# Reordered tail schedule of the routing and shared-FFN phases, with the shared output sums split into their own plan events

A Trainium2 kernel in raw Bass, reviewed for correctness before it was run.

## The reference

~~~python
import numpy as np
import jax
import jax.numpy as jnp
def _softmax(x, axis=-1):
    return jax.nn.softmax(x, axis=axis)
def _gelu(x):
    return jax.nn.gelu(x, approximate=True)
def _silu(x):
    return jax.nn.silu(x)
def _sigmoid(x):
    return jax.nn.sigmoid(x)
def _layernorm(x, axis=-1, eps=1e-05):
    m = jnp.mean(x, axis=axis, keepdims=True)
    v = jnp.var(x, axis=axis, keepdims=True)
    return (x - m) / jnp.sqrt(v + eps)
def _scatter_add(tgt, idx, src, axis=0):
    return tgt.at[idx].add(src)
def _segment_sum(src, seg, n):
    return jax.ops.segment_sum(src, seg, n)
kernel_name = 'mk_xattn_ffn_d1_seqx_r4_d366f7'
def setup_inputs(seed: int=0):
    np.random.seed(seed)
    _w = jnp.asarray
    def _rec_inputs():
        import jax
        import jax.numpy as jnp
        _rk = jax.random.key(seed)
        x = 0.002226 + 0.9996 * jax.random.normal(jax.random.fold_in(_rk, 1), (2, 1024, 256), jnp.float32)
        _lenS = 1024 - jax.random.randint(jax.random.fold_in(_rk, 7), (2,), 0, max(1, 1024 // 4) + 1, jnp.int32)
        _lenS2 = 77 - jax.random.randint(jax.random.fold_in(_rk, 8), (2,), 0, max(1, 77 // 4) + 1, jnp.int32)
        _ctx_1024P = jax.random.normal(jax.random.fold_in(_rk, 11), (2, 16, 256), jnp.float32)
        _ctx_1024c = jax.random.dirichlet(jax.random.fold_in(_rk, 511), 0.3 * jnp.ones((16,), jnp.float32), (2, 77))
        _ctx_1024t = jnp.einsum('bsk,bkd->bsd', _ctx_1024c, _ctx_1024P)
        _ctx_1024t = _ctx_1024t * jax.lax.rsqrt(jnp.mean(jnp.square(_ctx_1024t)) + 1e-12) * 0.953939
        ctx_1024 = -0.000125008 + 0.999885 * (_ctx_1024t + 0.3 * jax.random.normal(jax.random.fold_in(_rk, 611), (2, 77, 256), jnp.float32))
        return (x, ctx_1024)
    x, ctx_1024 = _rec_inputs()
    def _L0_xattn_setup():
        import jax, jax.numpy as jnp
        import numpy as np
        EPS = 1e-05
        def layer_norm(x, g, b):
            mu = jnp.mean(x, axis=-1, keepdims=True)
            var = jnp.var(x, axis=-1, keepdims=True)
            return (x - mu) * jax.lax.rsqrt(var + EPS) * g + b
        key = jax.random.key(seed)
        ks = jax.random.split(key, 8)
        dim, heads, dim_head = (256, 16, 64)
        inner = heads * dim_head
        b, n, m = (8, 1024, 64)
        s = dim ** (-0.5)
        return {'x': jax.random.normal(ks[0], (b, n, dim), jnp.float32), 'latents': jax.random.normal(ks[1], (b, m, dim), jnp.float32), 'ln_m_g': jnp.ones((dim,), jnp.float32), 'ln_m_b': jnp.zeros((dim,), jnp.float32), 'ln_l_g': jnp.ones((dim,), jnp.float32), 'ln_l_b': jnp.zeros((dim,), jnp.float32), 'Wq': jax.random.normal(ks[2], (dim, inner), jnp.float32) * s, 'Wkv': jax.random.normal(ks[3], (dim, 2 * inner), jnp.float32) * s, 'Wout': jax.random.normal(ks[4], (inner, dim), jnp.float32) * s}
    _L0_xattn_all = _L0_xattn_setup()
    _L0_xattn_in = {k: v for k, v in _L0_xattn_all.items() if k in ('ln_m_g', 'ln_m_b', 'ln_l_g', 'ln_l_b', 'Wq', 'Wkv', 'Wout')}
    del _L0_xattn_all
    def _L0_ffn_setup():
        import jax, jax.numpy as jnp
        import numpy as np
        B, S, D = (2, 512, 256)
        E, G, K = (32, 8, 4)
        H, SH = (512, 512)
        CAP_FACTOR = 1.25
        def _l2norm(v):
            n = jnp.linalg.norm(v, axis=-1, keepdims=True)
            return v / jnp.maximum(n, 1e-12)
        key = jax.random.key(seed)
        ks = jax.random.split(key, 10)
        x = jax.random.normal(ks[0], (B, S, D), jnp.float32)
        group_centroids = jax.random.normal(ks[1], (G, D), jnp.float32) * 0.02
        expert_centroids = jax.random.normal(ks[2], (E, D), jnp.float32) * 0.02
        bias = jnp.zeros((E,), jnp.float32)
        sd_in = 1.0 / np.sqrt(D).astype(np.float32)
        sd_h = 1.0 / np.sqrt(H).astype(np.float32)
        wg = jax.random.normal(ks[3], (E, D, H), jnp.float32) * sd_in
        wu = jax.random.normal(ks[4], (E, D, H), jnp.float32) * sd_in
        wd = jax.random.normal(ks[5], (E, H, D), jnp.float32) * sd_h
        sg = jax.random.normal(ks[6], (D, SH), jnp.float32) * sd_in
        su = jax.random.normal(ks[7], (D, SH), jnp.float32) * sd_in
        sd_w = jax.random.normal(ks[8], (SH, D), jnp.float32) * sd_h
        return dict(x=x, group_centroids=group_centroids, expert_centroids=expert_centroids, bias=bias, wg=wg, wu=wu, wd=wd, sg=sg, su=su, sd=sd_w)
    _L0_ffn_all = _L0_ffn_setup()
    _L0_ffn_in = {k: v for k, v in _L0_ffn_all.items() if k in ('group_centroids', 'expert_centroids', 'bias', 'wg', 'wu', 'wd', 'sg', 'su', 'sd')}
    del _L0_ffn_all
    return {'x': x, 'ctx_1024': ctx_1024, 'L0_xattn_ln_m_g': _L0_xattn_in['ln_m_g'], 'L0_xattn_ln_m_b': _L0_xattn_in['ln_m_b'], 'L0_xattn_ln_l_g': _L0_xattn_in['ln_l_g'], 'L0_xattn_ln_l_b': _L0_xattn_in['ln_l_b'], 'L0_xattn_Wq': _L0_xattn_in['Wq'], 'L0_xattn_Wkv': _L0_xattn_in['Wkv'], 'L0_xattn_Wout': _L0_xattn_in['Wout'], 'L0_ffn_group_centroids': _L0_ffn_in['group_centroids'], 'L0_ffn_expert_centroids': _L0_ffn_in['expert_centroids'], 'L0_ffn_bias': _L0_ffn_in['bias'], 'L0_ffn_wg': _L0_ffn_in['wg'], 'L0_ffn_wu': _L0_ffn_in['wu'], 'L0_ffn_wd': _L0_ffn_in['wd'], 'L0_ffn_sg': _L0_ffn_in['sg'], 'L0_ffn_su': _L0_ffn_in['su'], 'L0_ffn_sd': _L0_ffn_in['sd']}
def reference(x, ctx_1024, L0_xattn_ln_m_g, L0_xattn_ln_m_b, L0_xattn_ln_l_g, L0_xattn_ln_l_b, L0_xattn_Wq, L0_xattn_Wkv, L0_xattn_Wout, L0_ffn_group_centroids, L0_ffn_expert_centroids, L0_ffn_bias, L0_ffn_wg, L0_ffn_wu, L0_ffn_wd, L0_ffn_sg, L0_ffn_su, L0_ffn_sd):
    import jax
    import jax.numpy as jnp
    def _L0_xattn_ref(x, latents, ln_m_g, ln_m_b, ln_l_g, ln_l_b, Wq, Wkv, Wout):
        import jax, jax.numpy as jnp
        import numpy as np
        EPS = 1e-05
        def layer_norm(x, g, b):
            mu = jnp.mean(x, axis=-1, keepdims=True)
            var = jnp.var(x, axis=-1, keepdims=True)
            return (x - mu) * jax.lax.rsqrt(var + EPS) * g + b
        heads, dim_head = (16, 64)
        scale = dim_head ** (-0.5)
        x = layer_norm(x, ln_m_g, ln_m_b)
        lat = layer_norm(latents, ln_l_g, ln_l_b)
        b, m, _ = lat.shape
        q = lat @ Wq
        kv_input = jnp.concatenate([x, lat], axis=1)
        kv = kv_input @ Wkv
        k, v = jnp.split(kv, 2, axis=-1)
        def split_heads(t):
            return t.reshape(t.shape[0], t.shape[1], heads, dim_head).transpose(0, 2, 1, 3)
        q, k, v = (split_heads(q), split_heads(k), split_heads(v))
        dots = jnp.einsum('bhid,bhjd->bhij', q, k) * scale
        attn = jax.nn.softmax(dots, axis=-1)
        out = jnp.einsum('bhij,bhjd->bhid', attn, v)
        out = out.transpose(0, 2, 1, 3).reshape(b, m, heads * dim_head)
        return out @ Wout
    def _L0_ffn_ref(x, group_centroids, expert_centroids, bias, wg, wu, wd, sg, su, sd):
        import jax, jax.numpy as jnp
        import numpy as np
        B, S, D = (2, 512, 256)
        E, G, K = (32, 8, 4)
        H, SH = (512, 512)
        CAP_FACTOR = 1.25
        def _l2norm(v):
            n = jnp.linalg.norm(v, axis=-1, keepdims=True)
            return v / jnp.maximum(n, 1e-12)
        b, s, d = x.shape
        xf = x.reshape(-1, d)
        N = xf.shape[0]
        shared = jax.nn.silu(xf @ sg) * (xf @ su) @ sd
        xn = _l2norm(xf)
        group_scores = xn @ _l2norm(group_centroids).T
        n_top_groups = max(1, G // 2)
        _, top_group_idx = jax.lax.top_k(group_scores, n_top_groups)
        expert_scores = xn @ _l2norm(expert_centroids).T + bias
        expert_to_group = jnp.arange(E) // (E // G)
        sel = jnp.zeros((N, G), xf.dtype).at[jnp.arange(N)[:, None], top_group_idx].set(1.0)
        group_mask = sel[:, expert_to_group]
        masked = expert_scores * group_mask + (1.0 - group_mask) * -1000000000.0
        top_scores, top_idx = jax.lax.top_k(masked, K)
        gates = jax.nn.softmax(top_scores, axis=-1)
        capacity = max(1, int(N / E * K * CAP_FACTOR))
        flat_e = top_idx.reshape(-1)
        flat_g = gates.reshape(-1)
        tok = jnp.repeat(jnp.arange(N), K)
        onehot = jax.nn.one_hot(flat_e, E, dtype=jnp.int32)
        pos = jnp.cumsum(onehot, axis=0)[jnp.arange(N * K), flat_e] - 1
        keep = pos < capacity
        e_s = jnp.where(keep, flat_e, E)
        p_s = jnp.where(keep, pos, 0)
        buf = jnp.zeros((E + 1, capacity, d), xf.dtype).at[e_s, p_s].set(xf[tok])[:E]
        h = jax.nn.silu(jnp.einsum('ecd,edh->ech', buf, wg)) * jnp.einsum('ecd,edh->ech', buf, wu)
        out_e = jnp.einsum('ech,ehd->ecd', h, wd)
        gathered = out_e[flat_e, jnp.minimum(pos, capacity - 1)]
        contrib = gathered * (flat_g * keep.astype(xf.dtype))[:, None]
        routed = jnp.zeros_like(xf).at[tok].add(contrib)
        return (shared + routed).reshape(b, s, d)
    x = x + _L0_xattn_ref(ctx_1024, _layernorm(x, axis=-1), L0_xattn_ln_m_g, L0_xattn_ln_m_b, L0_xattn_ln_l_g, L0_xattn_ln_l_b, L0_xattn_Wq, L0_xattn_Wkv, L0_xattn_Wout)
    x = x + _L0_ffn_ref(_layernorm(x, axis=-1), L0_ffn_group_centroids, L0_ffn_expert_centroids, L0_ffn_bias, L0_ffn_wg, L0_ffn_wu, L0_ffn_wd, L0_ffn_sg, L0_ffn_su, L0_ffn_sd)
    return x
_drawn_inputs = setup_inputs
def setup_inputs(seed=0):
    import zlib
    import numpy as np
    out = dict(_drawn_inputs(seed))
    spreads = {'L0_xattn_ln_m_g': (1.0, 0.2),
     'L0_xattn_ln_m_b': (0.0, 0.1),
     'L0_xattn_ln_l_g': (1.0, 0.2),
     'L0_xattn_ln_l_b': (0.0, 0.1),
     'L0_ffn_bias': (0.0, 0.1)}
    factors = {}
    for name, (base, spread) in spreads.items():
        noise = np.random.default_rng([zlib.crc32(name.encode()), seed]).standard_normal(out[name].shape)
        drawn = base * np.exp(spread * noise) if base else spread * noise
        out[name] = jnp.asarray(drawn.astype(out[name].dtype))
    for name, factor in factors.items():
        out[name] = (out[name] * factor).astype(out[name].dtype)
    return out
~~~

## The kernel before

This version passed the check below.

Parts that the change does not touch are left out, as marked.

~~~python
from contextlib import ExitStack
import concourse.bass as bass
from concourse import mybir
F32 = mybir.dt.float32
F32R = mybir.dt.float32r
I32 = mybir.dt.int32
U32 = mybir.dt.uint32
ALU = mybir.AluOpType
ACT = mybir.ActivationFunctionType
AX = mybir.AxisListType
P = 128
class Chain:
    def __init__(self, eng, sem):
        self.eng, self.sem, self.n = eng, sem, 0
    def done(self, ins):
        self.n += 1
        ins.then_inc(self.sem, 1)
    def wait(self):
        self.eng.wait_ge(self.sem, self.n)
QUADS = 4
KEY_TILES = 9
TURNS = 8
TURNS_B = TURNS // 2
GROUPS = 4
GT = 4
LAST_D = QUADS - 1
LAST_T = TURNS - 1
FILLS = 5
SCATTERS = GT * 4
WPIECES = 3
HIDS = 4
NCHUNKS = 4
KEY_PIECES = 3
def turn_slots():
    slots = []
    for d in range(QUADS):
# ... lines 37 to 90 left out
        for h in range(2):
            for kt in range(KEY_TILES):
                slots.append([own("st", d, h, kt)] + ([own("add", d, h, kt)] if kt else []) + after.get((h, kt), []))
    return slots
def extra_events():
    extra = {}
# ... lines 97 to 113 left out
    for i in range(4):
# ... lines 115 to 117 left out
        d(7 + 2 * i, ("zl", i))
    a(16, ("stat_a", 0))
    b(16, ("stat_b", 0))
    a(17, ("stat_a", 1))
    b(17, ("stat_b", 1))
    put(17, 1, 7, "end", ("root", 0), ("root", 1))
    a(18, ("norm_a", 0))
    b(18, ("norm_b", 0))
    d(18, ("norm_c", 0))
    ring(19, ("turned", 0, 0))
    a(19, ("low", 0, 0))
    b(19, ("norm_a", 1))
    d(19, ("norm_b", 1))
    ring_early(20, ("turned", 0, 1))
    c(20, ("low", 0, 1))
    ring(20, ("score", 0))
    a(20, ("scored", 0), ("top", 0))
    b(20, ("mask_a", 0))
    d(20, ("mask_b", 0))
    a(21, ("best_a", 0))
    b(21, ("best_b", 0))
    d(21, ("norm_c", 1))
    put(22, 0, 4, "end", ("gexp", 0))
    c(22, ("hot_a", 0))
    a(22, ("hot_b", 0))
    b(22, ("hot_c", 0))
    d(22, ("gates", 0))
    ring(23, ("pos", 0))
    a(23, ("places_a", 0))
    b(23, ("places_b", 0))
    ring_early(24, ("turned", 1, 0))
    c(24, ("low", 1, 0))
    ring(24, ("turned", 1, 1))
    a(24, ("low", 1, 1))
    ring(25, ("score", 1))
    a(25, ("scored", 1), ("top", 1))
    b(25, ("mask_a", 1))
    d(25, ("mask_b", 1))
    c(26, ("best_a", 1))
    a(26, ("best_b", 1), ("hot_a", 1))
    b(26, ("hot_b", 1))
    d(26, ("hot_c", 1))
    put(26, 1, 4, "end", ("gexp", 1))
    ring(27, ("pos", 1))
    a(27, ("places_a", 1))
    b(27, ("gates", 1))
    d(27, ("places_b", 1))
    spots = [(0, 2), (0, 7), (1, 2), (1, 7)]
    for i in range(SCATTERS):
        put(24 + i // 4, *spots[i % 4], "end", ("scat", 0, i))
        put(28 + i // 4, *spots[i % 4], "end", ("scat", 1, i))
    put(30, 0, 6, "end", ("wload", 0))
    put(30, 1, 3, "end", ("ws", 0))
    d(30, ("wl", 0))
    put(31, 0, 0, "end", ("wload", 1))
    put(31, 0, 5, "end", ("ws", 1))
    put(31, 1, 1, "end", ("wl", 1))
    put(31, 1, 5, "end", ("stat_a", 2))
    put(31, 1, 6, "end", ("stat_b", 2), ("wload", 2))
    put(31, 1, 8, "end", ("root", 2))
    return extra
def whole_plan():
    before = [("w", 0), ("kv", 0), ("zn",), ("k", 0, 0), ("kv", 1), ("hi", "k", 0, 0, (0, 1)), ("k", 0, 1),
              ("lo", "k", 0, 0), ("hi", "k", 0, 1, (0, 1)), ("q", 0, 0), ("zc",), ("lo", "k", 0, 1), ("k", 0, 2),
              ("hi", "q", 0, 0, (0, 1)), ("hi", "q", 0, 0, (2, 3)), ("hi", "k", 0, 2, (0, 1)), ("lo", "q", 0, 0),
              ("lo", "k", 0, 2), ("max", 0, 0, 0), ("v", 0, 0), ("bstat", 0), ("v", 0, 1), ("broot", 0),
              ("max", 0, 0, 1), ("bstat", 1), ("v", 0, 2), ("broot", 1), ("max", 0, 0, 2), ("max", 0, 0, 3),
              ("row", 0, 0)]
    plan = [(ev, 0) for ev in before]
    slots, extra = turn_slots(), extra_events()
    ahead = [ev for slot in slots for ev, back in slot if back == -1]
    assert set(ahead) <= set(before), set(ahead) - set(before)
    for T in range(TURNS):
        for slot in slots:
            more = extra.get((T,) + slot[0][0][1:], [])
            for n, (ev, back) in enumerate(slot):
                place = "row" if ev[0] == "row" else "mid" if n == len(slot) - 1 else None
                plan += [(new, T) for at, new in more if at == place]
                late = (ev, T - back) == (("out", LAST_D - 1, 1), LAST_T)
                if 0 <= T - back < TURNS and not late:
                    plan.append((ev, T - back))
                    if (ev, T - back) == (("out", LAST_D - 1, 0), LAST_T):
                        plan.append((("out", LAST_D - 1, 1), LAST_T))
                elif T == 0 and ev[0] == "out":
                    plan.append((("cen", ev[2]), 0))
            plan += [(new, T) for at, new in more if at == "end"]
    end = [ev for slot in slots for ev, back in slot if back == 1]
    assert [ev[0] for ev in end] == ["av"] * 3 + ["sum", "norm", "out", "out"]
    scats = [[("scat", g, i) for i in range(SCATTERS)] for g in range(GROUPS)]
    av, total, norm, outs = end[:3], end[3], end[4], end[5:]
    def hidden(c, ht):
        return [("up", c, ht), ("silu", c, ht)] + ([("high", c, ht - 1)] if ht else []) + \
               [("hid", c, ht)] + ([("lowh", c, ht - 1)] if ht else [])
    def last(c):
        return [("high", c, HIDS - 1), ("lowh", c, HIDS - 1)] + \
               ([("up", c + 1, 0), ("silu", c + 1, 0), ("hid", c + 1, 0)] if c < NCHUNKS - 1 else []) + \
               [("down", c), ("accout", c)]
    tail = av + [("up", 0, 0), ("norm_a", 2), ("norm_b", 2), total, ("silu", 0, 0), ("hid", 0, 0), ("up", 0, 1),
                 ("turned", 2, 0), ("turned", 2, 1), norm, ("silu", 0, 1), ("low", 2, 0), ("low", 2, 1), ("norm_c", 2),
                 ("hid", 0, 1), ("up", 0, 2), ("score", 2)] + outs
    tail += [("silu", 0, 2), ("high", 0, 0), ("lowh", 0, 0), ("scored", 2), ("hid", 0, 2), ("ws", 2), ("wl", 2),
             ("stat_a", 3), ("stat_b", 3), ("up", 0, 3), ("root", 3), ("high", 0, 1), ("lowh", 0, 1), ("top", 2),
             ("silu", 0, 3), ("high", 0, 2), ("lowh", 0, 2), ("hid", 0, 3), ("mask_a", 2), ("mask_b", 2),
             ("high", 0, 3), ("lowh", 0, 3), ("best_a", 2), ("best_b", 2), ("up", 1, 0), ("down", 0), ("accout", 0),
             ("norm_a", 3), ("norm_b", 3), ("silu", 1, 0), ("hid", 1, 0), ("turned", 3, 0), ("turned", 3, 1),
             ("hot_a", 2), ("up", 1, 1), ("hot_b", 2), ("hot_c", 2), ("low", 3, 0), ("low", 3, 1), ("gexp", 2),
             ("norm_c", 3), ("silu", 1, 1), ("high", 1, 0), ("hid", 1, 1), ("lowh", 1, 0), ("score", 3), ("pos", 2),
             ("up", 1, 2), ("gates", 2), ("places_a", 2), ("places_b", 2)] + scats[2]
    tail += [("silu", 1, 2), ("high", 1, 1), ("hid", 1, 2), ("lowh", 1, 1), ("up", 1, 3), ("scored", 3), ("top", 3),
             ("silu", 1, 3), ("high", 1, 2), ("hid", 1, 3), ("lowh", 1, 2), ("mask_a", 3), ("mask_b", 3),
             ("best_a", 3), ("best_b", 3)] + last(1) + [("hot_a", 3), ("hot_b", 3), ("hot_c", 3), ("gexp", 3)]
    tail += hidden(2, 1) + [("pos", 3), ("gates", 3), ("places_a", 3), ("places_b", 3)] + scats[3]
    tail += hidden(2, 2) + hidden(2, 3) + last(2)
    for ht in range(HIDS):
        tail += (hidden(3, ht) if ht else []) + ([("ws1", ht)] if ht < WPIECES else [])
    tail += last(3)[:-1] + [("feed",), ("erow", 0), ("erow", 1)] + last(3)[-1:]
    return plan + [(ev, LAST_T) for ev in tail]
ROUTE_KINDS = ("turned", "score", "pos")
JOB_KINDS = ("k", "q", "v", "row", "sum", "out", "cen", "zt", "erow") + ROUTE_KINDS
def xattn_moe(nc, x, ctx_in, ln_m_g, ln_m_b, ln_l_g, ln_l_b, Wq, Wkv, Wout, group_c, expert_c, e_bias,
              wg, wu, wd, sg, su, sd, out):
    B, S, D = x.shape
    CT = ctx_in.shape[1]
    INNER = Wq.shape[1]
    DH = 64
    H = INNER // DH
    HP = H // 2
    DT = D // P
    QT_N = S // P
    NT = B * QT_N
    NTOK = B * S
    KEYS = S + CT
    KT_N = QT_N + 1
    G, E = group_c.shape[0], expert_c.shape[0]
    TOPG, TOPK = G // 2, 4
    PER_G = E // G
    HID = wg.shape[2]
    HT = HID // P
    CAP = max(1, int(NTOK / E * TOPK * 1.25))
    CAP_TILES = [(c, min(P, CAP - c)) for c in range(0, CAP, P)]
    CTL = len(CAP_TILES)
    SLOTS = E * CAP
    RW = D + 16
    TOK, GATES, IDS = D, D + 1, D + 1 + TOPK
    EPS = 1e-5
    GE = G + E
    FP = 64
    FJ = CAP // FP
    GTOK = GT * P
    PLAN = whole_plan()
    SCORES = [ev for ev, T in PLAN if ev[0] == "st" and T == 0]
    JOB, HI_N = {}, {}
    ROUTE_RING = 1 << 20
    jobs, route_jobs = 0, 0
    for ev, T in PLAN:
        if ev[0] in ROUTE_KINDS and ev[1] >= GROUPS // 2:
            JOB[ev, T] = ROUTE_RING + route_jobs
            route_jobs += 1
        elif ev[0] in JOB_KINDS:
            JOB[ev, T] = jobs
            jobs += 1
        if ev[0] == "down":
            for i in range(4):
                JOB["y", ev[1], i] = jobs
                jobs += 1
        if ev[0] == "hi" and ev[4][-1] == (1 if ev[1] == "k" else 3):
            HI_N[ev[1:4], T] = len(HI_N) + 1
    TURNED_IN = [T for ev, T in PLAN if ev[0] == "turned" and ev[2] == DT - 1]
    J_EXPERT = JOB[("erow", 0), LAST_T]
# ... lines 287 to 289 left out
    NCHUNK = NTOK // 512
    O_T = QUADS
    MAX_T = O_T * 8
    PIECE = -(-(KEYS - 1) // KEY_PIECES) // 2 * 2
    PIECE_W = KEYS - (KEY_PIECES - 1) * PIECE
    assert PIECE_W >= PIECE and PIECE_W % 2 == 1 and PIECE_W < 512
    ST_T = O_T * 2 * KT_N
    ADD_T = O_T * 2 * (KT_N - 1)
    xslots = nc.dram_tensor("x_slots", [SLOTS + NTOK * TOPK, RW], F32, kind="Internal").ap()
    acc = nc.dram_tensor("acc_rows", [NTOK + CAP, D], F32, kind="Internal").ap()
    acc_halves = acc.rearrange("t (h d) -> (t h) d", h=2)
    assert CAP_TILES[-1][1] * 2 == P and D == 2 * P
    with ExitStack() as stack:
        def sb(name, shape, dt=F32):
            return stack.enter_context(nc.sbuf_tensor(name, shape, dt))
        def sem(name):
            return stack.enter_context(nc.semaphore(name))
        x_sb = sb("x_sb", [P, NT, D])
        spare = sb("spare", [P, 2 * 512])
        ctx_sb = spare[0:CT, 0:B * D].rearrange("p (t d) -> p t d", t=B)
# ... lines 310 to 313 left out
        W = DT * HID
        R_KV = 2 * DT * B * KEYS
        R_PAIR = 4 * (KEYS + 1)
        R_REST = 2 * R_PAIR + 4 * S + 2 * DT * 2 * P + 2 * P
        arena_r = sb("arena_r", [P, R_KV + R_REST], F32R)
        R_VALS = 2 * KT_N * 512
        arena = sb("arena", [P, R_VALS + 2 * KT_N * P + DT * 3 * P + 6 * 512])
        def carver(mem, start=0):
            at = [start]
            def carve(words, pattern=None, **dims):
                at[0] += words
                part = mem[:, at[0] - words:at[0]]
                return part.rearrange(pattern, **dims) if pattern else part
            return carve
        carve = carver(arena_r)
        kvT_hi, kvT_lo = (carve(DT * B * KEYS, "p (k n) -> p k n", k=DT) for _ in range(2))
# ... lines 330 to 341 left out
        R_SUM = R_VALS + 2 * KT_N * P + DT * 3 * P + 2 * 512
# ... lines 343 to 357 left out
        xg, y_sb = ([carve(CTL * n, "p (c n) -> p c n", c=CTL) for _ in range(2)] for n in (RW, D))
        silu = [carve(512) for _ in range(2)]
        assert 6 * W + 2 * CTL * (RW + D) + 2 * 512 <= R_VALS + KT_N * P
        shared_raw = [arena[:, R_VALS:R_VALS + W]]
# ... lines 362 to 364 left out
        def gate_up(pieces, i):
            return pieces[i].rearrange("p (k n) -> p k n", k=DT)
        def down_of(piece):
            return piece.rearrange("p (k n) -> p k n", k=HT)
        h_row = [kvT[:, g % 2, g // 2 * KEYS:g // 2 * KEYS + GT * RW].rearrange("p (t d) -> p t d", t=GT)
                 for g in range(GROUPS)]
# ... lines 371 to 417 left out
        ROWK = [slice(0, DH), slice(DH, P)]
        OTHER = [slice(DH, P), slice(0, DH)]
        MROW = [slice(DH, DH + 4), slice(0, 4)]
        K2ROWS = [DH + 4, P]
        ps_m = stack.enter_context(nc.psum_tensor("ps_m", [P, 3, 512], F32))
        ps_st = stack.enter_context(nc.psum_tensor("ps_st", [P, 2, 512], F32))
        ps_o = stack.enter_context(nc.psum_tensor("ps_o", [P, 512], F32))
        ps_t = [stack.enter_context(nc.psum_tensor(f"ps_t{i}", [P, 512], F32)) for i in range(2)]
# ... lines 426 to 465 left out
        def add_of(T, d, h, kt):
            return T * ADD_T + (d * 2 + h) * (KT_N - 1) + kt
        def bank_of(j):
            return route_bank[j % 2] if j >= ROUTE_RING else ps_t[j % 2][:, :]
        def free_of(j):
            return (route_free if j >= ROUTE_RING else job_free)[j % 2]
        def ready_of(j):
            return (route_ready if j >= ROUTE_RING else job_ready)[j % 2]
        def bank_free(eng, j, more=0):
            eng.wait_ge(free_of(j), j % ROUTE_RING // 2 + 1 + more)
        def job_done(eng, j, more=0):
            eng.wait_ge(free_of(j), j % ROUTE_RING // 2 + 2 + more)
        def job_filled(eng, j, more=0):
            eng.wait_ge(ready_of(j), j % ROUTE_RING // 2 + 1 + more)
        def pair_of(T, pp):
# ... lines 481 to 483 left out
        def _(sp):
# ... lines 485 to 499 left out
            load_pair(0)
            sp.dma_start(x_sb[:, QT_N:NT, :], x[1].rearrange("(t p) d -> p t d", p=P)).then_inc(x_in[2], 16)
            sp.dma_start(wout_sb[:, :, :], Wout.rearrange("(h p) n -> p h n", p=P)).then_inc(wout_in, 16)
            spare_rows = xslots[0:SLOTS, :].rearrange("(e j p) d -> j p e d", e=E, p=FP)
# ... lines 504 to 520 left out
            for n, (ev, T) in enumerate(PLAN):
# ... lines 522 to 531 left out
                if ev[0] == "fill":
                    j = ev[1]
                    sp.wait_ge(fill_ready, j + 1)
                    sp.dma_start(acc[NTOK + j * FP:NTOK + (j + 1) * FP, :], fill[:, j % 2, 0:D]).then_inc(init_out, 16)
                    sp.dma_start(spare_rows[j], fill[:, j % 2, :].unsqueeze(1).broadcast_to([FP, E, RW]))\
                        .then_inc(init_out, 16)
# ... lines 538 to 555 left out
                if ev[0] == "accout":
# ... lines 557 to 559 left out
                    sp.dma_start(acc[c * 512:(c + 1) * 512, :].rearrange("(t p) d -> p t d", p=P),
                                 x_sb[:, c * 4:c * 4 + 4, :]).then_inc(acc_in, 16)
            def feed(par, turn, weights):
                e = turn * 2 + par
# ... lines 564 to 578 left out
            for b in range(B):
                sp.dma_start(out[b], acc[b * S:(b + 1) * S, :]).then_inc(final_out, 16)
            sp.wait_ge(final_out, 16 * B)
        @block.gpsimd
        def _(pool):
# ... lines 584 to 628 left out
            for ev, T in PLAN:
# ... lines 630 to 641 left out
                if kind == "add":
# ... lines 643 to 648 left out
                    pool.tensor_tensor(total, probsT[0:rows, h, 0, :] if kt == 1 else total, probsT[0:rows, h, kt, :],
                                       ALU.add).then_inc(added, 1)
                if kind == "norm":
                    job_done(pool, JOB[("sum", ev[1]), T])
# ... lines 653 to 674 left out
            pool.wait_ge(acc_in, 16 * NCHUNK)
            def add(par, turn):
                e = turn * 2 + par
                pool.wait_ge(ysb_ready, e * CTL + CTL + 2)
# ... lines 679 to 691 left out
        def _(pe):
# ... lines 693 to 706 left out
            pe.wait_ge(pair_consts, 1)
            def up(slot, width, ht, x_hi, x_lo, g0):
                pe.wait_ge(gu_free, g0 + ht + 1)
                c = slice(ht * P, (ht + 1) * P)
# ... lines 711 to 715 left out
                mm.then_inc(gu_ready, 1)
            def down(slot, tiles, banks, g0, claim, done):
                d_h, d_l, d_raw = down_of(ws_hi[slot][2]), down_of(ws_lo[slot][2]), down_of(w_raw[slot][:, 2 * W:3 * W])
                order = [(k, c) for k in range(HT) for c in range(2)]
# ... lines 720 to 937 left out
        def _(dve):
# ... lines 939 to 1029 left out
            def count_experts(g):
# ... lines 1031 to 1039 left out
                if g < GROUPS - 1:
                    seq.done(dve.tensor_tensor(carries[:, :], before[:, GT - 1, :], chosen[:, GT - 1, :], ALU.add))
            def gates(g):
                h = group(g)
                dve.wait_ge(gate_exp, g + 1)
# ... lines 1045 to 1054 left out
                seq.wait()
            def places_a(g, jn):
                h = group(g)
                job_filled(dve, jn)
                pos = bank_of(jn)[:, 0:GT * E].rearrange("p (t e) -> p t e", t=GT)
                dve.tensor_tensor(picked[g], onehot[g], pos.unsqueeze(2).broadcast_to([P, GT, TOPK, E]), ALU.mult)\
                   .then_inc(free_of(jn), 1)
                job_done(dve, jn)
                seq.done(dve.tensor_reduce(pos_of[:, :, :], picked[g], AX.X, ALU.add))
                seq.wait()
            def places_b(g):
                h = group(g)
                seq.done(dve.tensor_scalar(keep[:, h, :], pos_of[:, :, :], float(CAP), None, ALU.is_lt))
# ... lines 1068 to 1078 left out
            def split_kv(half):
                c = slice(half * 512, (half + 1) * 512)
                for k in range(DT):
# ... lines 1082 to 1084 left out
                    dve.tensor_scalar(kvT[:, k, c], z_bank[half][k], gb[:, 0, k:k + 1], gb[:, 1, k:k + 1],
                                      ALU.mult, ALU.add).then_inc(kv_raw, 1)
                dve.wait_ge(kv_raw, half * DT + DT)
                for k in (1, 0):
# ... lines 1089 to 1093 left out
            for ev, T in PLAN:
# ... lines 1095 to 1135 left out
                if kind == "ze":
                    c = slice(KEYS + a * 256, KEYS + (a + 1) * 256)
                    jn = JOB[("zt", a), T]
                    bank, free = bank_of(jn), free_of(jn)
                    job_filled(dve, jn)
                    for k in range(DT):
                        ins = dve.tensor_scalar(kvT[:, k, c], bank[:, k * 256:(k + 1) * 256], gb[:, 0, k:k + 1],
                                                gb[:, 1, k:k + 1], ALU.mult, ALU.add)
                        if k == DT - 1:
                            ins.then_inc(free, 1)
# ... lines 1146 to 1154 left out
                if kind == "lo":
                    _, which, pp, i = ev
                    jn = JOB[ev[1:], T]
                    bank, free = bank_of(jn), free_of(jn)
                    lo, w = ((0, 512), (512, 512), (S, CT))[i]
                    dve.wait_ge(pair_hi, HI_N[ev[1:], T])
# ... lines 1161 to 1175 left out
                if kind == "row":
                    _, d, h = ev
                    r = MROW[h]
                    c = d % 2 * 512
                    job_filled(dve, jn)
                    dve.tensor_tensor(q2[h][r, c:c + 512], bank[r, :],
                                      mask4[r, :, :].rearrange("p a n -> p (a n)"), ALU.mult).then_inc(free, 1)
                if kind == "sum":
                    job_filled(dve, jn)
                    dve.reciprocal(rinv[:, :], bank[:, :]).then_inc(free, 1)
                if kind == "cen":
                    job_filled(dve, jn)
                    dve.tensor_copy(cT[:, a, :], bank[:, 0:GE]).then_inc(free, 1)
                if kind == "out":
                    t = T // TURNS_B * QT_N + a % 2 * GT + ev[2] * 2
                    job_filled(dve, jn)
                    dve.tensor_tensor(x_sb[:, t:t + 2, :], x_sb[:, t:t + 2, :],
                                      bank[:, :].rearrange("p (t n) -> p t n", t=2), ALU.add).then_inc(free, 1)
                    if T % TURNS_B == TURNS_B - 1 and a >= 2:
                        job_done(dve, jn)
                if kind == "stat_a":
                    for t in range(GT):
                        seq.done(dve.bn_stats(stats[:, t, :], x_sb[:, a * GT + t, :]))
                    seq.wait()
                if kind == "stat_b":
                    for t in range(GT):
                        seq.done(dve.bn_aggr(mv[:, a * GT + t, :], stats[:, t, :]))
                    seq.wait()
                    dve.sem_inc(var_ready, 1)
                if kind in ("norm_a", "norm_b"):
                    h = group(a)
                    if kind == "norm_a":
                        dve.wait_ge(std_ready, roots_in + 2 + 2 * (a + 1))
                        seq.done(dve.reciprocal(rstd[:, h], std[:, h]))
                        seq.wait()
                    for t in range(a * GT, a * GT + 2) if kind == "norm_a" else range(a * GT + 2, (a + 1) * GT):
                        seq.done(dve.tensor_scalar(h_tile(t), x_sb[:, t, :], mv[:, t, 0:1], rstd[:, t:t + 1],
                                                   ALU.subtract, ALU.mult))
                    if kind == "norm_b":
                        seq.wait()
                        dve.sem_inc(h_ready, 1)
                if kind == "norm_c":
                    h = group(a)
                    seq.done(dve.tensor_tensor(rnorm[:, h], rnorm[:, h], rstd[:, h], ALU.mult))
# ... lines 1220 to 1223 left out
                    seq.wait()
                if kind == "low":
                    _, g, k = ev
                    jn = JOB[("turned", g, k), T]
                    c = slice(g * GTOK, (g + 1) * GTOK)
                    dve.wait_ge(h_hi, g * DT + k + 1)
                    dve.tensor_tensor(hT_lo[:, k, c], bank_of(jn)[:, :], hT_hi[:, k, c].bitcast(F32), ALU.subtract)\
                       .then_inc(free_of(jn), 1)
                if kind == "scored":
                    jn = JOB[("score", a), T]
                    job_filled(dve, jn)
                    dve.tensor_tensor(sc, bank_of(jn)[:, 0:GT * GE].rearrange("p (t g) -> p t g", t=GT),
                                      ssq[:, group(a)].unsqueeze(2).broadcast_to([P, GT, GE]), ALU.mult)\
                       .then_inc(free_of(jn), 1)
                if kind == "top":
                    job_done(dve, JOB[("score", a), T])
                    top4(a, sc, G)
                if kind == "mask_a":
                    mask_groups_a(a)
                if kind == "mask_b":
                    mask_groups_b(a)
                if kind == "best_a":
                    top4(a, masked, E)
                if kind == "best_b":
                    best_experts(a)
                if kind == "hot_a":
                    hot(a, onehot[a], E)
                if kind == "hot_b":
                    seq.done(dve.tensor_reduce(chosen, onehot[a].rearrange("p t k e -> p t e k"), AX.X, ALU.add))
                    seq.wait()
                if kind == "hot_c":
                    count_experts(a)
                if kind == "gates":
                    gates(a)
                if kind == "places_a":
                    places_a(a, JOB[("pos", a), T])
                if kind == "places_b":
                    places_b(a)
                if kind == "erow":
                    dve.wait_ge(xe_hi_done, a + 1)
                    dve.tensor_tensor(xe_lo[:, a, :], bank[:, 0:CAP], xe_hi[:, a, :].bitcast(F32), ALU.subtract)\
                       .then_inc(free, 1)
                if kind == "hid":
                    n = a * HT + ev[2]
                    ht = ev[2]
                    dve.wait_ge(hid_done, n + 1)
                    dve.wait_ge(silu_done, n + 1)
                    dve.tensor_tensor(hid32[ht][:, :], silu[ht % 2][:, :], ps_st[:, ht % 2, :], ALU.mult)\
                       .then_inc(gu_free, 1)
                if kind == "lowh" and a:
                    low_hid(a * HT + ev[2])
                if kind == "wl" and a < 2:
                    dve.wait_ge(w_hi_done, a + 1)
                    dve.tensor_tensor(ws_lo[0][a], shared_raw[0], ws_hi[0][a].bitcast(F32), ALU.subtract)\
                       .then_inc(w_lo_done, 1)
                if kind == "down":
                    for i in range(4):
                        jn = JOB["y", a, i]
                        job_filled(dve, jn)
                        t = a * GT + i
                        dve.tensor_tensor(x_sb[:, t, :], bank_of(jn)[:, 0:D], x_sb[:, t, :], ALU.add)\
                           .then_inc(free_of(jn), 1)
                if kind == "ws1":
                    weights_lo_1 = slice(a * W, (a + 1) * W)
                    dve.wait_ge(w_hi_done, WPIECES + a + 1)
                    dve.tensor_tensor(ws_lo[1][a], w_raw[1][:, weights_lo_1], ws_hi[1][a].bitcast(F32),
                                      ALU.subtract).then_inc(w_lo_done, 1)
            def weights_lo(slot, idx, piece):
                dve.wait_ge(w_hi_done, idx + 1)
                dve.tensor_tensor(ws_lo[slot][piece], w_raw[slot][:, piece * W:(piece + 1) * W],
                                  ws_hi[slot][piece].bitcast(F32), ALU.subtract).then_inc(w_lo_done, 1)
            def hidden(g0, width, between=None):
                split = width // P * P
                def low(ht):
                    dve.wait_ge(hid_hi_done, g0 + ht + 1)
                    dve.tensor_tensor(hid_lo[:, ht, 0:split], hid32[ht][:, 0:split],
                                      hid_hi[:, ht, 0:split].bitcast(F32), ALU.subtract).then_inc(hid_done, 1)
                for ht in range(HT):
                    dve.wait_ge(hid_done, g0 + ht + 1)
                    dve.wait_ge(silu_done, g0 + ht + 1)
                    dve.tensor_tensor(hid32[ht][:, 0:width], silu[ht % 2][:, 0:width],
                                      ps_st[:, ht % 2, 0:width], ALU.mult).then_inc(gu_free, 1)
                    if ht:
                        low(ht - 1)
                    if between:
                        between(ht)
                low(HT - 1)
            def rows_lo(par, turn):
                for k in range(DT):
                    jn = J_EXPERT + par * DT + k
                    dve.wait_ge(xe_hi_done, turn * (2 * DT) + par * DT + k + 1)
                    dve.tensor_tensor(xe_lo[:, k, :], bank_of(jn)[:, 0:CAP], xe_hi[:, k, :].bitcast(F32),
                                      ALU.subtract).then_inc(free_of(jn), 1)
            def slot_gates(par, turn):
                e = turn * 2 + par
                dve.wait_ge(rows_in[par], turn * 48 + 48)
                dve.wait_ge(ysb_free, e + 1)
                dve.tensor_copy(ids[:, par, 0:CTL - 1], xg[par][:, 0:CTL - 1, TOK]).then_inc(ids_done, 1)
                dve.tensor_scalar(ids[:, par, CTL - 1:CTL], xg[par][:, CTL - 1, TOK:TOK + 1], 2.0, half_row[:, 0:1],
                                  ALU.mult, ALU.add).then_inc(ids_done, 1)
                dve.scalar_tensor_tensor(picks[:, :, :], xg[par][:, :, IDS:IDS + TOPK], iota_e[:, bass.ds(e, 1)],
                                         xg[par][:, :, GATES:GATES + TOPK], ALU.is_equal, ALU.mult)\
                   .then_inc(picked_up, 1)
                dve.wait_ge(picked_up, e + 1)
                dve.tensor_reduce(slot_gate[:, par, :], picks[:, :, :], AX.X, ALU.add).then_inc(ids_done, 1)
            def expert(par, turn, more=True):
                n = turn * (2 * WPIECES) + (par + 2) * WPIECES
                hidden(NCHUNK * HT + turn * (2 * HT) + par * HT, CAP,
                       (lambda ht: ht < 2 and weights_lo(par, n + ht, ht)) if more else None)
                slot_gates(par, turn)
# ... lines 1334 to 1343 left out
        def _(act):
# ... lines 1345 to 1347 left out
            act.wait_ge(consts, 1)
            def root(n, lo, cnt, rows=P):
                act.wait_ge(var_ready, n)
                act.activation(std[0:rows, lo:lo + cnt], mv[0:rows, lo:lo + cnt, 1], ACT.Sqrt, bias=eps[0:rows, :])\
                   .then_inc(std_ready, 1)
            root(1, 0, GT)
            root(2, GT, GT)
            root(3, NT, B, CT)
            root(4, 0, GT)
            root(5, GT, GT)
            act.wait_ge(small_in, 16 * 8)
            act.activation(sq_junk[:, :], cen[:, :], ACT.Square, accum_out=cstat[:, 0:1]).then_inc(act_seq, 1)
# ... lines 1360 to 1366 left out
            for ev, T in PLAN:
                kind, a = ev[0], ev[1] if len(ev) > 1 else None
                if (ev, T) in JOB:
                    jn = JOB[ev, T]
                    bank, free = bank_of(jn), free_of(jn)
                if kind == "kv":
                    for k in (1, 0):
# ... lines 1374 to 1378 left out
                if kind == "broot":
                    root(6 + a, QT_N, QT_N)
                    if a == 1:
                        act.preload_act_table(ACT.Exp)
                if kind == "zl":
                    c = slice(KEYS + a * 256, KEYS + (a + 1) * 256)
                    job_done(act, JOB[("zt", a), T])
                    act.activation(kvT_hi[:, :, c], kvT[:, :, c], ACT.Copy).then_inc(kv_hi, 1)
                if kind == "root":
                    g = a
                    act.wait_ge(var_ready, stats_in + g + 1)
# ... lines 1390 to 1392 left out
                    if g == 1:
                        act.preload_act_table(ACT.Exp)
                if kind == "turned":
                    c = slice(a * GTOK, (a + 1) * GTOK)
                    if a == GROUPS - 1 and ev[2] == 0:
                        act.wait_ge(xslots_out, 16 * SCATTERS * 2)
                    job_filled(act, jn)
                    act.activation(hT[a][:, ev[2], :], bank[:, :], ACT.Copy)
                    act.activation(hT_hi[:, ev[2], c], bank[:, :], ACT.Copy).then_inc(h_hi, 1)
                if kind == "gexp":
                    h = slice(a * GT, (a + 1) * GT)
                    act.wait_ge(gate_in, a + 1)
# ... lines 1405 to 1408 left out
                if kind == "hi":
                    _, which, pp, i, parts = ev
                    jn = JOB[(which, pp, i), T]
                    lo, w = ((0, 512), (512, 512), (S, CT))[i]
                    job_filled(act, jn)
                    for part in parts:
                        h = part % 2
                        if which == "k":
                            ins = act.activation(k1[pp][h][ROWK[h], lo:lo + w], bank_of(jn)[ROWK[h], 0:w], ACT.Copy)
                        else:
                            ins = act.activation(q1[h][(ROWK if part < 2 else OTHER)[h], lo:lo + w],
                                                 bank_of(jn)[ROWK[h], 0:w], ACT.Copy, scale=DH ** -0.5)
                    if parts[-1] == (1 if which == "k" else 3):
                        ins.then_inc(pair_hi, 1)
# ... lines 1423 to 1449 left out
                if kind == "silu":
                    n, ht = a * HT + ev[2], ev[2]
                    act.wait_ge(gu_ready, n + 1)
                    act.activation(silu[ht % 2][:, :], ps_m[:, ht % 2, :], ACT.Silu).then_inc(silu_done, 1)
                if kind == "erow":
                    job_filled(act, jn)
# ... lines 1456 to 1464 left out
            def weights_hi(slot, piece):
                act.activation(ws_hi[slot][piece], w_raw[slot][:, piece * W:(piece + 1) * W], ACT.Copy)\
                   .then_inc(w_hi_done, 1)
            def activate(g0, width, between=None):
                split = width // P * P
                def high(ht):
                    act.wait_ge(gu_free, g0 + ht + 2 + 1)
                    act.activation(hid_hi[:, ht, 0:split], hid32[ht][:, 0:split], ACT.Copy)\
# ... lines 1473 to 1482 left out
            def rows_hi(par, turn):
                for k in range(DT):
                    jn = J_EXPERT + par * DT + k
                    job_filled(act, jn, turn * DT)
                    act.activation(xe_hi[:, k, :], bank_of(jn)[:, 0:CAP], ACT.Copy).then_inc(xe_hi_done, 1)
            def expert(par, turn, more=True):
                def first_pieces(ht):
# ... lines 1490 to 1513 left out
_INS = ['x', 'ctx_1024', 'L0_xattn_ln_m_g', 'L0_xattn_ln_m_b', 'L0_xattn_ln_l_g', 'L0_xattn_ln_l_b', 'L0_xattn_Wq',
        'L0_xattn_Wkv', 'L0_xattn_Wout', 'L0_ffn_group_centroids', 'L0_ffn_expert_centroids', 'L0_ffn_bias',
        'L0_ffn_wg', 'L0_ffn_wu', 'L0_ffn_wd', 'L0_ffn_sg', 'L0_ffn_su', 'L0_ffn_sd']
def kernel(**inputs):
# ... lines 1518 to 1523 left out
    for name in _INS:
        a = _np.ascontiguousarray(inputs[name])
        arrays[f"in_{name}_dram"] = a
        args.append(nc.dram_tensor(f"in_{name}_dram", a.shape, _mybir.dt.from_np(a.dtype), kind="ExternalInput").ap())
    out = nc.dram_tensor("out_0_dram", inputs['x'].shape, F32, kind="ExternalOutput").ap()
# ... lines 1529 to 1532 left out
~~~

## The change

The tail of the shared event plan is rearranged so that group 2's routing (top experts, one-hot, positions, gates, places) finishes around the first shared down projection, and group 3's routing finishes before the second. The four adds of a down projection into `x_sb` become separate `("acc", c, i)` events. VectorE can then interleave them with the normalisation of group 3 instead of sitting through all four. The aim is to keep TensorE, VectorE and ScalarE busy while the last two groups are routed and scattered.

~~~diff
--- before.py
+++ after.py
@@ -207,27 +207,30 @@
     av, total, norm, outs = end[:3], end[3], end[4], end[5:]
     def hidden(c, ht):
         return [("up", c, ht), ("silu", c, ht)] + ([("high", c, ht - 1)] if ht else []) + \
                [("hid", c, ht)] + ([("lowh", c, ht - 1)] if ht else [])
-    def last(c):
+    def sums(c):
+        return [("acc", c, i) for i in range(4)] + [("accout", c)]
+    def last(c, between=[]):
         return [("high", c, HIDS - 1), ("lowh", c, HIDS - 1)] + \
                ([("up", c + 1, 0), ("silu", c + 1, 0), ("hid", c + 1, 0)] if c < NCHUNKS - 1 else []) + \
-               [("down", c), ("accout", c)]
+               between + [("down", c)] + sums(c)
     tail = av + [("up", 0, 0), ("norm_a", 2), ("norm_b", 2), total, ("silu", 0, 0), ("hid", 0, 0), ("up", 0, 1),
                  ("turned", 2, 0), ("turned", 2, 1), norm, ("silu", 0, 1), ("low", 2, 0), ("low", 2, 1), ("norm_c", 2),
                  ("hid", 0, 1), ("up", 0, 2), ("score", 2)] + outs
-    tail += [("silu", 0, 2), ("high", 0, 0), ("lowh", 0, 0), ("scored", 2), ("hid", 0, 2), ("ws", 2), ("wl", 2),
-             ("stat_a", 3), ("stat_b", 3), ("up", 0, 3), ("root", 3), ("high", 0, 1), ("lowh", 0, 1), ("top", 2),
-             ("silu", 0, 3), ("high", 0, 2), ("lowh", 0, 2), ("hid", 0, 3), ("mask_a", 2), ("mask_b", 2),
-             ("high", 0, 3), ("lowh", 0, 3), ("best_a", 2), ("best_b", 2), ("up", 1, 0), ("down", 0), ("accout", 0),
-             ("norm_a", 3), ("norm_b", 3), ("silu", 1, 0), ("hid", 1, 0), ("turned", 3, 0), ("turned", 3, 1),
-             ("hot_a", 2), ("up", 1, 1), ("hot_b", 2), ("hot_c", 2), ("low", 3, 0), ("low", 3, 1), ("gexp", 2),
-             ("norm_c", 3), ("silu", 1, 1), ("high", 1, 0), ("hid", 1, 1), ("lowh", 1, 0), ("score", 3), ("pos", 2),
-             ("up", 1, 2), ("gates", 2), ("places_a", 2), ("places_b", 2)] + scats[2]
-    tail += [("silu", 1, 2), ("high", 1, 1), ("hid", 1, 2), ("lowh", 1, 1), ("up", 1, 3), ("scored", 3), ("top", 3),
-             ("silu", 1, 3), ("high", 1, 2), ("hid", 1, 3), ("lowh", 1, 2), ("mask_a", 3), ("mask_b", 3),
-             ("best_a", 3), ("best_b", 3)] + last(1) + [("hot_a", 3), ("hot_b", 3), ("hot_c", 3), ("gexp", 3)]
-    tail += hidden(2, 1) + [("pos", 3), ("gates", 3), ("places_a", 3), ("places_b", 3)] + scats[3]
+    tail += [("silu", 0, 2), ("high", 0, 0), ("lowh", 0, 0), ("scored", 2), ("top", 2), ("hid", 0, 2), ("ws", 2), ("wl", 2),
+             ("stat_a", 3), ("stat_b", 3), ("up", 0, 3), ("root", 3), ("high", 0, 1), ("lowh", 0, 1),
+             ("mask_a", 2), ("mask_b", 2), ("silu", 0, 3), ("high", 0, 2), ("lowh", 0, 2), ("hid", 0, 3),
+             ("best_a", 2), ("best_b", 2), ("high", 0, 3), ("lowh", 0, 3), ("hot_a", 2), ("hot_b", 2), ("hot_c", 2),
+             ("gexp", 2), ("up", 1, 0), ("down", 0), ("pos", 2), ("silu", 1, 0), ("norm_a", 3), ("acc", 0, 0), ("acc", 0, 1),
+             ("norm_b", 3), ("acc", 0, 2), ("acc", 0, 3), ("accout", 0), ("gates", 2), ("places_a", 2), ("places_b", 2),
+             ("hid", 1, 0), ("turned", 3, 0), ("turned", 3, 1), ("up", 1, 1), ("low", 3, 0), ("low", 3, 1),
+             ("norm_c", 3)] + scats[2]
+    tail += [("silu", 1, 1), ("high", 1, 0), ("hid", 1, 1), ("lowh", 1, 0), ("score", 3), ("up", 1, 2), ("scored", 3),
+             ("top", 3), ("silu", 1, 2), ("high", 1, 1), ("hid", 1, 2), ("lowh", 1, 1), ("mask_a", 3), ("mask_b", 3),
+             ("up", 1, 3), ("best_a", 3), ("best_b", 3), ("silu", 1, 3), ("high", 1, 2), ("hid", 1, 3), ("lowh", 1, 2),
+             ("gexp", 3), ("hot_a", 3), ("hot_b", 3), ("hot_c", 3)]
+    tail += last(1, [("pos", 3), ("gates", 3), ("places_a", 3), ("places_b", 3)] + scats[3]) + hidden(2, 1)
     tail += hidden(2, 2) + hidden(2, 3) + last(2)
     for ht in range(HIDS):
         tail += (hidden(3, ht) if ht else []) + ([("ws1", ht)] if ht < WPIECES else [])
     tail += last(3)[:-1] + [("feed",), ("erow", 0), ("erow", 1)] + last(3)[-1:]
@@ -1275,15 +1278,14 @@
                 if kind == "wl" and a < 2:
                     dve.wait_ge(w_hi_done, a + 1)
                     dve.tensor_tensor(ws_lo[0][a], shared_raw[0], ws_hi[0][a].bitcast(F32), ALU.subtract)\
                        .then_inc(w_lo_done, 1)
-                if kind == "down":
-                    for i in range(4):
-                        jn = JOB["y", a, i]
-                        job_filled(dve, jn)
-                        t = a * GT + i
-                        dve.tensor_tensor(x_sb[:, t, :], bank_of(jn)[:, 0:D], x_sb[:, t, :], ALU.add)\
-                           .then_inc(free_of(jn), 1)
+                if kind == "acc":
+                    jn = JOB["y", a, ev[2]]
+                    job_filled(dve, jn)
+                    t = a * GT + ev[2]
+                    dve.tensor_tensor(x_sb[:, t, :], bank_of(jn)[:, 0:D], x_sb[:, t, :], ALU.add)\
+                       .then_inc(free_of(jn), 1)
                 if kind == "ws1":
                     weights_lo_1 = slice(a * W, (a + 1) * W)
                     dve.wait_ge(w_hi_done, WPIECES + a + 1)
                     dve.tensor_tensor(ws_lo[1][a], w_raw[1][:, weights_lo_1], ws_hi[1][a].bitcast(F32),
~~~

## The check

The check is the build for the chip, then a run in the instruction-level simulator with its race detector on. The run must end, and the outputs must be finite and agree with the reference within bounds. The ways it can end:

A. it passes
B. a data race: two accesses to the same memory (SBUF, PSUM or DRAM) that nothing orders, a PSUM bank conflict among them
C. a semaphore race: a wait that different increments can meet, or an increment or clear that is not ordered with a wait and can change what the wait sees
D. deadlock or hang: instructions wait on each other for ever, whether the build finds the cycle, the simulator stops, or the run times out
E. NaN or inf turns up in an output or on the way
F. wrong values: finite, but they differ from the reference by more than the check allows
G. a read of memory that was never written or still holds another tile's data, or an access out of bounds
H. the build refuses the kernel: no space, an operand or instruction that the hardware rules do not allow, or a check of the builder such as low-precision accumulation
I. the chip stops the program with an error

## The review, before the run

All engines walk one `PLAN`, so two things decide the result. Each wait must be fed by an event that can be reached without passing that wait, and each ordering that previously came from plan order must still exist through semaphores.

**Split of the adds.** `JOB["y", c, i]` is still numbered at `down`, so the `ps_t` ring is unchanged. Each `acc` makes one `free_of(jn)` increment, four per chunk, as before. `last(3)[:-1]` still drops only `accout`, so `acc` 3 precedes `erow`. Safe.

**Down 0 against VectorE.** TensorE needs `acc` 0,0 and 0,1 before it can refill the two banks. Only `norm_a` 3 stands before them on VectorE, and it needs `root` 3, which ScalarE meets earlier. There is no cycle.

**Route ring.** The jobs are now R0 and R1 turned 2, R2 score 2, R3 pos 2, R4 and R5 turned 3, R6 score 3, R7 pos 3.
- R5 waits for R3, which `places_a` 2 frees earlier in the plan.
- R6 waits for R4 (`low` 3,0), and R7 waits for R5.
- `top` 3 waits for 6//2+2 = 5, which is the initial credit plus R0, R2, R4 and R6.

These counts are right.

**Shared routing scratch.** `sc`, `chosen` and `pos_of` are reused by group 3 only after `places_a` 2 has waited for pos 2. VectorE program order and `seq.wait()` cover the rest. The adjacent pair `scored`/`top` already occurs in groups 0 and 1, and `best_b`/`hot_a` in group 1.

**`gexp` 3 before `hot_a` 3.** `best_b` 3 is already past. Even if `gate_in` rose later, VectorE would reach it without ScalarE.

**`hid_done`.** The visible `lowh` branch runs on VectorE only for chunks above 0, so chunk 0's increments come from elsewhere. VectorE's chunk 1 increments follow `acc` 0,3, hence down 0, hence every chunk 0 low part. Safe.

**`xslots_out`: the least trusted place.** ScalarE at turned 3,0 executes `act.wait_ge(xslots_out, 16 * SCATTERS * 2)`. That is 16·16·2 = 512, meant to say that the 32 scatters of groups 0 and 1 have finished before `hT[3]` is written. All 64 scatters appear to count on this one semaphore.

The number carries that meaning only if every group 2 scatter either increments after the wait has passed or waits for all earlier scatters.

In the old plan this held transitively:
- ScalarE's wait came before its `h_hi` increments.
- `low` 3,0 and 3,1 on VectorE waited for `h_hi`.
- `places_b` 2 came later on VectorE, and the group 2 scatters need its slots.

In the new plan `gates` 2, `places_a` 2 and `places_b` 2 come before turned 3 and `low` 3. VectorE's waits up to `places_b` 2 are on `gexp` 2 and pos 2, both independent of ScalarE's turned 3. Listing `scats[2]` after `norm_c` 3 does not help. The visible `turned`, `low` and `norm_c` work is on ScalarE and VectorE, so GpSimd can run ahead to the scatters once the places are ready.

If a scatter of group 0 were late, for example 31 done out of 32, one completed group 2 scatter would still bring the count to 31·16 + 16 = 512. ScalarE could then overwrite bytes still being read. The Trainium skill, "DMA: Bandwidth & Descriptors", says DMA completion is not FIFO and warns that DMAs in flight on one semaphore can fill each other's counts. In simulated time the early scatters have probably finished, so values would be right, but the increment and the wait are unordered.

The hidden GpSimd scatter handler could close this with a wait on ScalarE's progress or on all earlier scatters. The old plan needed no such wait, and the diff adds none.

**Other risks.** `onehot[2]`, `onehot[3]` and `picked` may share memory with buffers still live at their new, earlier positions; their carving is not shown. Numerics are unchanged, as the additions are the same.

Chances: A 0.31, B 0.07, C 0.51, D 0.04, E 0.005, F 0.03, G 0.02, H 0.01, I 0.005.

Forecast: C

## The result

The version failed with a semaphore race.

~~~text
SemaphoreRace: Pool (I-2079) increments semaphore 107:xslots_out from 512 to 528 and is not ordered after Activation (I-13139)'s wait for it >= 512, which can be met by Pool (I-1581) (incremented it to 16), Pool (I-1599) (incremented it to 32), Pool (I-1613) (incremented it to 48), Pool (I-1631) (incremented it to 64), Pool (I-1642) (incremented it to 80), Pool (I-1660) (incremented it to 96), Pool (I-1674) (incremented it to 112), Pool (I-1692) (incremented it to 128), Pool (I-1703) (incremented it to 144), Pool (I-1721) (incremented it to 160), Pool (I-1735) (incremented it to 176), Pool (I-1753) (incremented it to 192), Pool (I-1764) (incremented it to 208), Pool (I-1782) (incremented it to 224), Pool (I-1796) (incremented it to 240), Pool (I-1814) (incremented it to 256), Pool (I-1826) (incremented it to 272), Pool (I-1844) (incremented it to 288), Pool (I-1858) (incremented it to 304), Pool (I-1876) (incremented it to 320), Pool (I-1887) (incremented it to 336), Pool (I-1905) (incremented it to 352), Pool (I-1919) (incremented it to 368), Pool (I-1937) (incremented it to 384), Pool (I-1948) (incremented it to 400), Pool (I-1966) (incremented it to 416), Pool (I-1980) (incremented it to 432), Pool (I-1998) (incremented it to 448), Pool (I-2009) (incremented it to 464), Pool ( [cut]
~~~

## The repair

A later version passed the same check. Against the failing version:

~~~diff
--- before.py
+++ after.py
@@ -215,22 +215,22 @@
                ([("up", c + 1, 0), ("silu", c + 1, 0), ("hid", c + 1, 0)] if c < NCHUNKS - 1 else []) + \
                between + [("down", c)] + sums(c)
     tail = av + [("up", 0, 0), ("norm_a", 2), ("norm_b", 2), total, ("silu", 0, 0), ("hid", 0, 0), ("up", 0, 1),
                  ("turned", 2, 0), ("turned", 2, 1), norm, ("silu", 0, 1), ("low", 2, 0), ("low", 2, 1), ("norm_c", 2),
                  ("hid", 0, 1), ("up", 0, 2), ("score", 2)] + outs
     tail += [("silu", 0, 2), ("high", 0, 0), ("lowh", 0, 0), ("scored", 2), ("top", 2), ("hid", 0, 2), ("ws", 2), ("wl", 2),
              ("stat_a", 3), ("stat_b", 3), ("up", 0, 3), ("root", 3), ("high", 0, 1), ("lowh", 0, 1),
              ("mask_a", 2), ("mask_b", 2), ("silu", 0, 3), ("high", 0, 2), ("lowh", 0, 2), ("hid", 0, 3),
              ("best_a", 2), ("best_b", 2), ("high", 0, 3), ("lowh", 0, 3), ("hot_a", 2), ("hot_b", 2), ("hot_c", 2),
-             ("gexp", 2), ("up", 1, 0), ("down", 0), ("pos", 2), ("silu", 1, 0), ("norm_a", 3), ("acc", 0, 0), ("acc", 0, 1),
-             ("norm_b", 3), ("acc", 0, 2), ("acc", 0, 3), ("accout", 0), ("gates", 2), ("places_a", 2), ("places_b", 2),
-             ("hid", 1, 0), ("turned", 3, 0), ("turned", 3, 1), ("up", 1, 1), ("low", 3, 0), ("low", 3, 1),
-             ("norm_c", 3)] + scats[2]
+             ("gexp", 2), ("norm_a", 3), ("norm_b", 3), ("up", 1, 0), ("turned", 3, 0), ("turned", 3, 1), ("down", 0),
+             ("pos", 2), ("low", 3, 0), ("low", 3, 1), ("silu", 1, 0), ("acc", 0, 0), ("acc", 0, 1), ("gates", 2),
+             ("acc", 0, 2), ("places_a", 2), ("acc", 0, 3), ("accout", 0), ("places_b", 2), ("norm_c", 3),
+             ("hid", 1, 0), ("up", 1, 1)] + scats[2]
     tail += [("silu", 1, 1), ("high", 1, 0), ("hid", 1, 1), ("lowh", 1, 0), ("score", 3), ("up", 1, 2), ("scored", 3),
              ("top", 3), ("silu", 1, 2), ("high", 1, 1), ("hid", 1, 2), ("lowh", 1, 1), ("mask_a", 3), ("mask_b", 3),
              ("up", 1, 3), ("best_a", 3), ("best_b", 3), ("silu", 1, 3), ("high", 1, 2), ("hid", 1, 3), ("lowh", 1, 2),
              ("gexp", 3), ("hot_a", 3), ("hot_b", 3), ("hot_c", 3)]
     tail += last(1, [("pos", 3), ("gates", 3), ("places_a", 3), ("places_b", 3)] + scats[3]) + hidden(2, 1)
     tail += hidden(2, 2) + hidden(2, 3) + last(2)
     for ht in range(HIDS):
         tail += (hidden(3, ht) if ht else []) + ([("ws1", ht)] if ht < WPIECES else [])
     tail += last(3)[:-1] + [("feed",), ("erow", 0), ("erow", 1)] + last(3)[-1:]
~~~

## Why

**The fault.** ScalarE, at the event `("turned", 3, 0)`, runs `act.wait_ge(xslots_out, 16 * SCATTERS * 2)`. `SCATTERS = GT * 4` is 16, so the threshold is 512. The tool shows `xslots_out` rising in steps of 16, so 512 is 32 scatters: the 16 of group 0 and the 16 of group 1. The wait then allows `act.activation(hT[a][:, ev[2], :], bank[:, :], ACT.Copy)` to write `hT[3]`.

Group 2's scatters raise the same semaphore. The count therefore names groups 0 and 1 only while every scatter of group 2 either increments after the wait has passed or waits for all earlier ones.

In the passing version the plan gave the first of these without an explicit wait:
- ScalarE passes its wait, copies, and raises `h_hi`.
- VectorE's `low` 3,0 and 3,1 wait with `dve.wait_ge(h_hi, g * DT + k + 1)`, that is for 7 and 8.
- `("gates", 2), ("places_a", 2), ("places_b", 2)` come later on VectorE.
- Group 2's scatters follow the places. The GpSimd handler is among the lines left out, but the outcomes of all three versions agree with this.

The change lists `("gates", 2), ("places_a", 2), ("places_b", 2)` before `("turned", 3, 0), ("turned", 3, 1)` and the two `low` events. VectorE then finishes the places with nothing behind it that depends on ScalarE's wait, and GpSimd may scatter. Putting `scats[2]` after `("norm_c", 3)` does not hold the scatters behind ScalarE's wait, because for these events plan position sets only the issue order within each engine.

The message follows by count. The increment "from 512 to 528" is the 33rd, the first scatter of group 2, and it "is not ordered after Activation (I-13139)'s wait for it >= 512".

**The repair.** It moves `("norm_a", 3), ("norm_b", 3)` and then `("turned", 3, 0), ("turned", 3, 1)` ahead of `("down", 0)`, and `("low", 3, 0), ("low", 3, 1)` ahead of `("places_a", 2)` and `("places_b", 2)`. The `h_hi` chain stands again between ScalarE's wait and the places. The norm events move because the turned jobs take group 3's normalised rows.

With that order only 32 scatters can have incremented when the wait is met, so 512 again means what it should. This is a cure and does not merely silence the check. It is a tacit one: no line states the dependence, and another reordering could lose it again.

The new places of `("gates", 2)` among the `acc` events, of `("norm_c", 3)`, and of `("hid", 1, 0), ("up", 1, 1)` are scheduling and are not needed for this fault. The split of the four adds into `acc` events and the `last(1, ...)` block stay as they were in a version that passes, so they are not the cause.

A semaphore of its own for each group's scatters would also separate the counts (not run).

**Not settled.** The evidence does not show whether the failing order gives wrong values in the simulator, or which bytes `hT[3]` shares with the sources of the early scatters. The tool text is cut, and a further report could follow it.

## On a chip

It could do harm, unless the GpSimd lines left out make group 2's scatters wait for all earlier ones: the Trainium skill, "DMA: Bandwidth & Descriptors", says DMA completion is not FIFO and that transfers in flight on one semaphore can fill each other's counts, so ScalarE could pass 512 with a scatter of group 0 or 1 unfinished and write `hT[3]` too early. That this would corrupt a scatter's source is inferred from the purpose of the wait, since the memory layout is left out above. No run on a chip is shown, and how often a late scatter would occur there is unknown.

## The review in hindsight

The review was right in both letter and place. The deciding step was to ask what gives the number 512 its meaning, and then to compare the two plans: "In the old plan this held transitively", through ScalarE's wait, `h_hi`, `low` and `places_b` 2. Its arithmetic, "31·16 + 16 = 512", describes what the reported race could allow, with the first scatter of group 2 as the intruding increment; the report itself shows that increment as the step from 512 to 528 and shows no late scatter. It also rejected the position of `scats[2]` in the list as an ordering.

One sentence is incomplete: "VectorE's waits up to `places_b` 2 are on `gexp` 2 and pos 2". On that stretch VectorE also waits on `std_ready` in `norm_a` 3 and on the down jobs in the four `acc` events. None of these depends on turned 3, since `root` 3 and `down` 0 both precede it in the plan, so the conclusion stands, but that step should have been shown.

## What to carry to other kernels

When a plan shared by several engines is reordered, list every wait whose threshold counts a prefix of the increments on a semaphore that later work also raises. For each one, find the chain that keeps the next increment behind the wait or behind all the counted increments, and check that every link survives the new order. Apart from the job numbers taken from it and the waits that they set, position in the shared list sets only the issue order within each engine; it orders neither other engines nor the completion of DMAs. If a count must stand for particular DMAs, give those DMAs their own semaphore, or keep the later ones behind the counting wait or behind the completion of those DMAs, by an explicit wait or by a chain of waits as in the repair.
